# A change to a kernel

A Trainium2 kernel in raw Bass. Each change is traced through the code before it is run; then its result is given, and at the end why.

## The inputs

From the reference program:

~~~python
kernel_name = 'mk_dlrm_tower_d1_rec_r8_79d60f'
~~~

The reference program's inputs, by name, type and shape:

~~~text
dense_ctx: float32 [2048, 16]
ids: int32 [2048, 40]
tbl_0: float32 [125000, 32]
tbl_1: float32 [12500, 32]
tbl_2: float32 [1250, 32]
tbl_3: float32 [125000, 32]
tbl_4: float32 [125000, 32]
tbl_5: float32 [1000, 32]
tbl_6: float32 [125000, 32]
tbl_7: float32 [1250, 32]
tbl_8: float32 [1250, 32]
tbl_9: float32 [12500, 32]
tbl_10: float32 [1000, 32]
tbl_11: float32 [1000, 32]
tbl_12: float32 [12500, 32]
tbl_13: float32 [125000, 32]
tbl_14: float32 [1000, 32]
tbl_15: float32 [1250, 32]
tbl_16: float32 [1250, 32]
tbl_17: float32 [125000, 32]
tbl_18: float32 [125000, 32]
tbl_19: float32 [1250, 32]
tbl_20: float32 [1000, 32]
tbl_21: float32 [1000, 32]
tbl_22: float32 [12500, 32]
tbl_23: float32 [1000, 32]
tbl_24: float32 [1250, 32]
tbl_25: float32 [12500, 32]
tbl_26: float32 [12500, 32]
tbl_27: float32 [1250, 32]
tbl_28: float32 [12500, 32]
tbl_29: float32 [1000, 32]
tbl_30: float32 [1000, 32]
tbl_31: float32 [1000, 32]
tbl_32: float32 [1000, 32]
tbl_33: float32 [1250, 32]
tbl_34: float32 [1000, 32]
tbl_35: float32 [1000, 32]
tbl_36: float32 [1000, 32]
tbl_37: float32 [1000, 32]
tbl_38: float32 [1000, 32]
tbl_39: float32 [1000, 32]
W_top1: float32 [32, 512]
b_top1: float32 [512]
W_top2: float32 [512, 256]
b_top2: float32 [256]
W_top3: float32 [256, 1]
L0_rec_W: float32 [780, 32, 32]
L0_rec_dense_w: float32 [780, 16]
L0_rec_dense_b: float32 [16]
L0_rec_gamma: float32 [16]
L0_rec_beta: float32 [16]
~~~

## The kernel

This version passes the check below. Parts that the changes do not touch are left out, as marked.

~~~python
from contextlib import ExitStack
import concourse.bass as bass
from concourse import mybir
F32 = mybir.dt.float32
F32R = mybir.dt.float32r
F16 = mybir.dt.float16
BF16 = mybir.dt.bfloat16
I32 = mybir.dt.int32
ALU = mybir.AluOpType
ACT = mybir.ActivationFunctionType
AX_X = mybir.AxisListType.X
P = 128
BATCH = 2048
FIELDS = 40
E = 32
D = 16
CH = 256
NCH = BATCH // CH
BT = CH // P
R = P // E
NC = FIELDS // R
H1, H2 = 512, 256
K1 = H1 // P
K2 = H2 // P
LN_EPS = 1e-3
GROUPS = [(c, a, R if a < c else R - 1) for c in range(NC) for a in range(c + 1)]
NG = len(GROUPS)
TILE0 = [sum(n for _, _, n in GROUPS[:g]) for g in range(NG + 1)]
NT = TILE0[-1]
STEP_START = [c * (c + 1) // 2 for c in range(NC + 1)]
LOOKED = 2
SMALL = (5, 10, 11, 14, 20, 21, 23, 29)
ORDER = SMALL + tuple(f for f in range(FIELDS) if f not in SMALL)
TABLE = 1000
KT = 8
KP = TABLE // KT
HT = KT // 2
FETCHED = NC - LOOKED
T_SLOTS = 3
Q_SLOTS = 3
XT_SLOT = [0, 1, 2, 3, 0, 1, 2, 0, 1, 3]
XT_SLOTS = max(XT_SLOT) + 1
ROW_SLOTS = 4
LAG = 2
W_PIECES = [(0, 3), (3, 5), (5, 7), (7, 9), (9, 10)]
STAGED = 3
W_TILES = [(TILE0[STEP_START[c0]], TILE0[STEP_START[c1]]) for c0, c1 in W_PIECES]
DOUBLE_AT = {4: 5, 10: 6, 16: 7, 22: 8, 32: 9}
LOOK_AT = {33 + t: (0, t) for t in range(KT)} | {42 + t: (1, t) for t in range(KT)}
MASK_AT = {g - 1: at for g, at in LOOK_AT.items()}
TURN_AT = {40: 0, 49: 1, 51: 2, 0: 3, 3: 4, 9: 5, 15: 6, 21: 7, 28: 8, 31: 9}
HIGH_AT = {g + 1: c for g, c in TURN_AT.items()}
AHEAD = 3
TOWER_AT = {5: "sum", 17: "turn", 18: 0, 19: 1, 20: 2, 23: 3, 24: "wide0", 26: "wide1", 27: "last"}
NORM_AT = 7
def build(nc, ids, small_ids, iota_in, ctx_in, W_in, dw_in, w1_in, w2_in, w3_in, b2_in, rows_in, ident_in, sel_in, *rest):
    tables, out = rest[:FIELDS], rest[FIELDS]
    with ExitStack() as ctx:
        def sb(name, shape, dt):
            return ctx.enter_context(nc.sbuf_tensor(name, shape, dt))
        def sem(name):
            return ctx.enter_context(nc.semaphore(name))
# ... lines 63 to 66 left out
        xt = sb("xt", [P, XT_SLOTS, CH], F32)
        rows = sb("rows", [P, ROW_SLOTS, BT, P], F32)
        parts = sb("parts", [P, 2, 2, CH], F32R)
        ids_all = sb("ids_all", [P, NCH, FETCHED * R * BT], I32)
        look_w = sb("look_w", [P, KT, 3, P], BF16)
        iota = sb("iota", [P, KT], F32)
        ident = sb("ident", [P, P], F32)
# ... lines 74 to 76 left out
        w2 = sb("w2", [P, K1, H2], F32)
# ... lines 78 to 85 left out
        hid1 = sb("hid1", [P, K1, CH], F32)
        hid2 = sb("hid2", [P, K2, CH], F32)
        h_parts = hid2[:, 0, :]
        y_sb = zct[0:1, :]
        masks = hid1[:, :, :].rearrange("p k b -> p (k b)").bitcast(BF16).rearrange("p (s c) -> p s c", s=2)
        ids16 = hid2[:, :, :].rearrange("p k b -> p (k b)").bitcast(F16)
        raw_tables = [x[:, :, :].rearrange("p k b -> p (k b)") for x in (hid1, w2)]
        raw_ids = xt[0:NCH * LOOKED * R, 0, :].bitcast(I32)
        part_ids = xt[0:NCH * LOOKED * R, 1, 0:CH // 2].bitcast(F16)
        flat_q = q_buf[:, :, :, :].rearrange("p g r b -> p (g r b)")
        flat_dw = dw[:, :, :].rearrange("p t d -> p (t d)")
        w_raw = []
# ... lines 98 to 106 left out
        t_ps = ctx.enter_context(nc.psum_tensor("t_ps", [P, T_SLOTS, R, CH], F32))
        side_ps = ctx.enter_context(nc.psum_tensor("side_ps", [P, 2, CH], F32))
        h_ps = ctx.enter_context(nc.psum_tensor("h_ps", [P, CH], F32))
        turn_ps = side_ps[:, 0, :]
        tower_ps = side_ps[:, 1, :]
        tables_split = nc.dram_tensor("tables_split", [LOOKED, P, KT * 3 * P], BF16, kind="Internal").ap()
        ids_small = nc.dram_tensor("ids_small", [NCH * LOOKED, R * CH], F16, kind="Internal").ap()
        x_spill = nc.dram_tensor("x_spill", [2, 2, E, R, CH], F32, kind="Internal").ap()
        ids_in = sem("ids_in")
        consts_in = sem("consts_in")
        ident_loaded, dw_loaded = sem("ident_loaded"), sem("dw_loaded")
        raw_in = [sem(f"raw_in{n}") for n in range(len(W_PIECES))]
        w_high_ready, w_split = sem("w_high_ready"), sem("w_split")
        w_top_ready, w_low_ready = sem("w_top_ready"), sem("w_low_ready")
        w_in = [sem(f"w_in{n}") for n in range(len(W_PIECES))]
        neg_made, zc_filled, h_cleared, look_cleared = (sem("neg_made"), sem("zc_filled"), sem("h_cleared"),
                                                        sem("look_cleared"))
        tables_in = [sem(f"tables_in{n}") for n in range(LOOKED)]
        tables_high, tables_rest, tables_mid = sem("tables_high"), sem("tables_rest"), sem("tables_mid")
        tables_low = sem("tables_low")
        tables_out = [sem(f"tables_out{n}") for n in range(LOOKED)]
        iota_loaded, small_in, small_ready, small_out = (sem("iota_loaded"), sem("small_in"), sem("small_ready"),
                                                         sem("small_out"))
        ids16_loaded, mask_ready, looked_up = sem("ids16_loaded"), sem("mask_ready"), sem("looked_up")
        half_loaded = [sem(f"half_loaded{n}") for n in range(2)]
        gathered = [sem(f"gathered{n}") for n in range(ROW_SLOTS)]
        turned, xt_ready, high_ready = sem("turned"), sem("xt_ready"), sem("high_ready")
        less_high, parts_ready = sem("less_high"), sem("parts_ready")
# ... lines 135 to 141 left out
        y_taken, y_stored = sem("y_taken"), sem("y_stored")
        block = ctx.enter_context(nc.Block())
        NORM_STEPS = 8
        PER_SLOT = FETCHED // ROW_SLOTS * R * BT * 16
        def by_part(c):
            return raw_tables[c][0:KP, :].rearrange("p (r t e) -> p r t e", r=R, t=KT)
        def split_tables(s):
            return look_w[0:KP, :, s, :].rearrange("p t (r e) -> p r t e", r=R)
        @block.sync
        def _(sp):
            def load_ctx(k):
                sp.dma_start(zc[:, :, D:2 * D], ctx_in[k]).then_inc(ctx_loaded, 16)
            def store_y(k):
                sp.wait_ge(y_taken, k + 1)
                sp.dma_start(out[k * CH:(k + 1) * CH, :].rearrange("b o -> o b"), y_sb).then_inc(y_stored, 16)
            def send_block(k, c):
                m, n = c % 2, k * NC + c
                sp.wait_ge(parts_ready, n + 1)
                if n >= 2:
                    sp.wait_ge(x_stacked[m], 32 * (n // 2))
                for r in range(R):
                    sp.dma_start(x_spill[m, :, :, r, :].rearrange("s e b -> e s b"),
                                 parts[E * r:E * r + E, m, :, :].bitcast(F32)).then_inc(spilled[m], 16)
            def stack_block(k, c):
                m, n = c % 2, k * NC + c
                sp.wait_ge(spilled[m], R * 16 * (n // 2 + 1))
                if k:
                    last_use = STEP_START[NC - 1] + c
                    sp.wait_ge(multiplied, (k - 1) * NG + last_use + 1)
                for half in range(2):
                    sp.dma_start(x_a[64 * half:64 * half + 64, c, :, :].bitcast(F32),
                                 x_spill[m].rearrange("s e r b -> (s e) r b")).then_inc(x_stacked[m], 16)
            def load_ids16(k, c):
                n = k * LOOKED + c
                if n:
                    sp.wait_ge(mask_ready, n * KT)
                if k > 1:
                    sp.wait_ge(lay3, k - 1)
                sp.dma_start(ids16, ids_small[n:n + 1, :].to_broadcast([P, R * CH])).then_inc(ids16_loaded, 16)
            def load_half(k, c, h):
                n = k * LOOKED + c
                if n == 1:
                    sp.wait_ge(tables_out[0], 16)
                sp.wait_ge(looked_up, (n - 1) * KT + HT * (h + 1))
                sp.dma_start(look_w[:, HT * h:HT * h + HT, :, :],
                             tables_split[c, :, HT * 3 * P * h:HT * 3 * P * (h + 1)]
                             .rearrange("p (t s c) -> p t s c", t=HT, s=3)).then_inc(half_loaded[h], 16)
            sp.dma_start(ids_all[:, :, :], ids).then_inc(ids_in, 16)
            sp.dma_start(raw_ids, small_ids).then_inc(small_in, 16)
            for c in reversed(range(LOOKED)):
                for r in range(R):
                    sp.dma_start(raw_tables[c][0:KP, r * KT * E:(r + 1) * KT * E],
                                 tables[ORDER[R * c + r]].rearrange("(p t) e -> p (t e)", t=KT))\
                      .then_inc(tables_in[c], 16)
            sp.dma_start(iota[:, :], iota_in).then_inc(iota_loaded, 16)
            sp.dma_start(ident[:, :], ident_in).then_inc(ident_loaded, 16)
            def load_raw(n):
                t0, t1 = W_TILES[n]
                sp.dma_start(w_raw[n], W_in[:, t0 * E:t1 * E]).then_inc(raw_in[n], 16)
            def keep_tables(c):
                sp.wait_ge(tables_low, LOOKED - c)
                sp.dma_start(tables_split[c], look_w[:, :, :, :].rearrange("p t s c -> p (t s c)"))\
                  .then_inc(tables_out[c], 16)
            def load_w(n):
                t0, t1 = W_TILES[n]
                sp.wait_ge(w_split, n + 1)
                if n >= STAGED:
                    for m in range(STAGED):
                        sp.wait_ge(w_in[m], 128)
                size = (t1 - t0) * E
                for q in range(P // E):
                    for part in range(2):
                        sp.dma_start(w_a[64 * part:64 * part + E, t0 * P + q * size:t0 * P + (q + 1) * size].bitcast(F32),
                                     w_stage[n][E * q:E * q + E, part, :].bitcast(F32)).then_inc(w_in[n], 16)
            for n in (0, 1, 2, 4):
                load_raw(n)
            sp.wait_ge(small_ready, 1)
            sp.dma_start(ids_small.rearrange("n (r b) -> (n r) b", r=R), part_ids).then_inc(small_out, 16)
            keep_tables(1)
            sp.wait_ge(small_out, 16)
            load_ids16(0, 0)
            load_w(0)
            sp.wait_ge(w_split, 3)
            load_raw(3)
            keep_tables(0)
            load_w(1)
            load_half(0, 1, 0)
            load_ids16(0, 1)
            load_half(0, 1, 1)
            send_block(0, 0)
            stack_block(0, 0)
            load_w(2)
            load_w(3)
            sp.dma_start(dw[:, :, :], dw_in).then_inc(dw_loaded, 16)
            load_w(4)
            send_block(0, 1)
            send_block(0, 2)
            stack_block(0, 1)
            stack_block(0, 2)
            for n in range(STAGED, len(W_PIECES)):
                sp.wait_ge(w_in[n], 128)
# ... lines 243 to 247 left out
            for k in range(NCH):
                for c in range(NC):
                    if c == 8 and k + 1 < NCH:
                        load_ids16(k + 1, 0)
                    if c == 8 and k:
                        store_y(k - 1)
                    if c >= AHEAD:
                        send_block(k, c)
                        stack_block(k, c)
                    if c == 5 and k + 1 < NCH:
                        load_half(k + 1, 0, 0)
                        load_half(k + 1, 0, 1)
                if k:
                    sp.wait_ge(y_stored, 16 * k)
                    load_ctx(k)
                if k + 1 < NCH:
                    load_half(k + 1, 1, 0)
                    load_ids16(k + 1, 1)
                    load_half(k + 1, 1, 1)
                    send_block(k + 1, 0)
                    stack_block(k + 1, 0)
                    send_block(k + 1, 1)
                    send_block(k + 1, 2)
                    stack_block(k + 1, 1)
                    stack_block(k + 1, 2)
            store_y(NCH - 1)
            sp.wait_ge(y_stored, 16 * NCH)
        @block.gpsimd
        def _(pool):
            pool.wait_ge(ids_in, 16)
            for k in range(NCH):
                for j in range(FETCHED):
                    n = k * FETCHED + j
                    if n >= ROW_SLOTS:
                        pool.wait_ge(turned, n - ROW_SLOTS + 1)
                    for r in range(R):
                        for t in range(BT):
                            i = (R * j + r) * BT + t
                            pool.indirect_dma_start(
                                rows[:, j % ROW_SLOTS, t, E * r:E * r + E], None, tables[ORDER[R * (j + LOOKED) + r]],
                                bass.IndirectOffsetOnAxis(ids_all[:, k, i:i + 1], 0))\
                                .then_inc(gathered[j % ROW_SLOTS], 16)
            for m in range(ROW_SLOTS):
                pool.wait_ge(gathered[m], NCH * PER_SLOT)
        @block.scalar
        def _(act):
            copy = ACT.Copy
            def first_parts(k, c, first):
                if c < LOOKED:
                    act.wait_ge(looked_up, (k * LOOKED + c + 1) * KT)
                else:
                    act.wait_ge(turned, k * FETCHED + c - LOOKED + 1)
                before = [x for x in range(c) if XT_SLOT[x] == XT_SLOT[c]]
                if before:
                    act.wait_ge(multiplied, k * NG + STEP_START[before[-1] + 1])
                elif not first:
                    step = max(x for x in range(NC) if XT_SLOT[x] == XT_SLOT[c])
                    act.wait_ge(multiplied, k * NG - NG + STEP_START[step + 1])
                nc.scalar.activation(xt[:, XT_SLOT[c], :], turn_ps, copy).then_inc(xt_ready, 1)
                if not first or c >= 2:
                    act.wait_ge(spilled[c % 2], k * (NC // 2 * R * 16) + R * 16 * (c // 2))
                nc.scalar.activation(parts[:, c % 2, 0, :], turn_ps, copy).then_inc(high_ready, 1)
            def low_part(k, c):
                act.wait_ge(less_high, k * NC + c + 1)
                nc.scalar.activation(parts[:, c % 2, 1, :], turn_ps, copy).then_inc(parts_ready, 1)
            def split_w(n):
                act.wait_ge(raw_in[n], 16)
                nc.scalar.activation(w_stage[n][:, 0, :], w_raw[n], copy).then_inc(w_high_ready, 1)
            def double_w(c):
                cols = slice(TILE0[STEP_START[c]] * P, TILE0[STEP_START[c + 1]] * P)
                for n, (c0, c1) in enumerate(W_PIECES):
                    if c0 == c:
                        act.wait_ge(w_in[n], 128)
                nc.scalar.activation(w_a[E:2 * E, cols], w_a[0:E, cols].bitcast(F32), copy).then_inc(w_top_ready, 1)
            def take_h(k):
                act.wait_ge(summed, k * NG + NG)
                nc.scalar.activation(h_parts, h_ps[:, :], copy).then_inc(h_taken, 1)
            def tower(k, piece):
                if piece == "turn":
# ... lines 327 to 336 left out
                elif piece != "sum":
                    act.wait_ge(lay1, k * K1 + piece + 1)
                    nc.scalar.activation(hid1[:, piece, :], tower_ps, ACT.Relu).then_inc(act1, 1)
            def root(k):
                act.wait_ge(var_ready, k + 1)
                nc.scalar.activation(stat[:, 1, :], stat[:, 1, :], ACT.Sqrt).then_inc(dev_ready, 1)
            def chunk(k, first, last):
                for g in range(NG):
                    if g == LAG - 1 and not first:
                        take_h(k - 1)
                    if g in HIGH_AT and (HIGH_AT[g] >= AHEAD or not last):
                        c = HIGH_AT[g]
                        low_part(k if c >= AHEAD else k + 1, c)
                    if g in TOWER_AT and not first:
                        tower(k - 1, TOWER_AT[g])
                    if g == NORM_AT + 7 and not first:
                        root(k - 1)
                    if g in TURN_AT and (TURN_AT[g] >= AHEAD or not last):
                        c = TURN_AT[g]
                        first_parts(k if c >= AHEAD else k + 1, c, first and c >= AHEAD)
                    if g in DOUBLE_AT and first:
                        double_w(DOUBLE_AT[g])
            act.wait_ge(ident_loaded, 16)
            nc.scalar.activation(neg_ident[:, :], ident[:, :], copy, scale=-1.0).then_inc(neg_made, 1)
            act.wait_ge(small_in, 16)
            nc.scalar.activation(part_ids, raw_ids, copy).then_inc(small_ready, 1)
            for n, c in enumerate(reversed(range(LOOKED))):
                act.wait_ge(tables_in[c], R * 16)
                if n:
                    act.wait_ge(tables_out[c + 1], 16)
                else:
                    act.wait_ge(look_cleared, 1)
                nc.scalar.activation(split_tables(0), by_part(c), copy).then_inc(tables_high, 1)
                act.wait_ge(tables_rest, n + 1)
                nc.scalar.activation(split_tables(1), by_part(c), copy).then_inc(tables_mid, 1)
                for piece in ((0, 1, 2), (3, 4))[n]:
                    split_w(piece)
            for c in range(AHEAD):
                first_parts(0, c, True)
                low_part(0, c)
                for step in ((0, 1, 2), (3,), (4,))[c]:
                    double_w(step)
            chunk(0, True, False)
            act.wait_ge(consts_in, 16 * 6)
            with act.Fori(1, NCH - 1) as k:
                chunk(k, False, False)
# ... lines 383 to 388 left out
        def _(dve):
            def split_w(n):
                dve.wait_ge(w_high_ready, n + 1)
                nc.vector.tensor_tensor(w_stage[n][:, 1, :], w_raw[n], w_stage[n][:, 0, :].bitcast(F32),
                                        ALU.subtract).then_inc(w_split, 1)
            def double_w(c):
                cols = slice(TILE0[STEP_START[c]] * P, TILE0[STEP_START[c + 1]] * P)
                for n, (c0, c1) in enumerate(W_PIECES):
                    if c0 == c:
                        dve.wait_ge(w_in[n], 128)
                nc.vector.tensor_copy(w_a[96:P, cols], w_a[64:96, cols].bitcast(F32)).then_inc(w_low_ready, 1)
            def multiply(k, g, first):
# ... lines 401 to 412 left out
            def wide(ap):
                return ap.unsqueeze(2).to_broadcast([P, BT, D])
            def const(n):
                return row_consts[:, n, :].unsqueeze(1).to_broadcast([P, BT, D])
            def norm(k, n):
                def after(count):
                    dve.wait_ge(ln_step, k * NORM_STEPS + count)
                v = nc.vector
                total, var, inv = stat[:, 0, :], stat[:, 1, :], stat[:, 2, :]
                if n == 0:
                    dve.wait_ge(sum_ready, k + 1)
                    h = tower_ps[:, 0:BT * D].rearrange("p (t d) -> p t d", t=BT)
                    v.tensor_tensor(h_sb[:, :, :], h, const(0), ALU.add).then_inc(ln_step, 1)
                elif n == 1:
                    after(1)
                    v.tensor_reduce(total, h_sb[:, :, :], AX_X, ALU.add).then_inc(ln_step, 1)
                elif n == 2:
                    after(2)
                    v.tensor_scalar(total, total, 1.0 / D, None, ALU.mult).then_inc(ln_step, 1)
                elif n == 3:
                    after(3)
                    v.tensor_tensor(h_sb[:, :, :], h_sb[:, :, :], wide(total), ALU.subtract).then_inc(ln_step, 1)
                elif n == 4:
                    after(4)
                    v.tensor_tensor(sq[:, :, :], h_sb[:, :, :], h_sb[:, :, :], ALU.mult).then_inc(ln_step, 1)
                elif n == 5:
                    after(5)
                    v.tensor_reduce(var, sq[:, :, :], AX_X, ALU.add).then_inc(ln_step, 1)
                elif n == 6:
                    after(6)
                    v.tensor_scalar(var, var, 1.0 / D, LN_EPS, ALU.mult, ALU.add).then_inc(var_ready, 1)
                elif n == 7:
                    v.tensor_tensor(sq[:, :, :], h_sb[:, :, :], const(1), ALU.mult).then_inc(ln_step, 1)
                    dve.wait_ge(dev_ready, k + 1)
                    v.reciprocal(inv, var).then_inc(ln_step, 1)
                elif n == 8:
                    after(NORM_STEPS)
                    v.tensor_tensor(h_sb[:, :, :], sq[:, :, :], wide(inv), ALU.mult).then_inc(z_ready, 1)
                elif n == 9:
                    dve.wait_ge(z_ready, 2 * k + 1)
                    v.tensor_tensor(zc[:, :, 0:D], h_sb[:, :, :], const(2), ALU.add).then_inc(z_ready, 1)
            def make_mask(k, c, t):
                n = (k * LOOKED + c) * KT + t
                if t == 0:
                    dve.wait_ge(ids16_loaded, (k * LOOKED + c) * 16 + 16)
                if not isinstance(n, int) or n >= 2:
                    dve.wait_ge(looked_up, n - 1)
                nc.vector.tensor_scalar(masks[0:KP, t % 2, :], ids16[0:KP, :], iota[0:KP, t:t + 1], None,
                                        ALU.is_equal).then_inc(mask_ready, 1)
            def chunk(k, first, last):
                for g in range(NG):
                    multiply(k, g, first)
                    if NORM_AT <= g < NORM_AT + 10 and not first:
                        norm(k - 1, g - NORM_AT)
                    if g in MASK_AT and not last:
                        make_mask(k + 1, *MASK_AT[g])
                    if g in DOUBLE_AT and first:
                        double_w(DOUBLE_AT[g])
            nc.vector.memset(look_w[:, :, :, :], 0.0).then_inc(look_cleared, 1)
            nc.vector.memset(h_ps[:, :], 0.0).then_inc(h_cleared, 1)
            nc.vector.memset(zc[:, :, E:E + 1], 1.0).then_inc(zc_filled, 1)
            nc.vector.memset(zc[:, :, E + 1:P], 0.0).then_inc(zc_filled, 1)
            for n, c in enumerate(reversed(range(LOOKED))):
                dve.wait_ge(tables_high, n + 1)
                nc.vector.tensor_tensor(by_part(c), by_part(c), split_tables(0), ALU.subtract).then_inc(tables_rest, 1)
                dve.wait_ge(tables_mid, n + 1)
                nc.vector.tensor_tensor(split_tables(2), by_part(c), split_tables(1), ALU.subtract)\
                  .then_inc(tables_low, 1)
                if n == 0:
                    for piece in range(3):
                        split_w(piece)
            dve.wait_ge(iota_loaded, 16)
            dve.wait_ge(tables_low, LOOKED)
            for t in range(KT):
                make_mask(0, 0, t)
                if t in (3, 7):
                    split_w(3 + t // 4)
            for step in range(3):
                double_w(step)
            for t in range(KT):
                make_mask(0, 1, t)
            for step in range(3, 5):
                double_w(step)
            chunk(0, True, False)
            dve.wait_ge(consts_in, 16 * 6)
            with dve.Fori(1, NCH - 1) as k:
                chunk(k, False, False)
# ... lines 500 to 503 left out
        def _(pe):
            mm = nc.tensor.matmul
            def turn(k, c, first):
                j = c - LOOKED
                pe.wait_ge(gathered[j % ROW_SLOTS], k * PER_SLOT + (j // ROW_SLOTS + 1) * R * BT * 16)
                if not first or c >= 1:
                    pe.wait_ge(parts_ready, k * NC + c)
                for t in range(BT):
                    last = mm(turn_ps[:, P * t:P * t + P], rows[:, j % ROW_SLOTS, t, :], ident[:, :],
                              is_transpose=True, start=(t == 0), stop=False, skip_group_check=True)
                last.then_inc(turned, 1)
            def look_up(k, c, t, first):
                if t == 0 and not (first and c == 0):
                    pe.wait_ge(parts_ready, k * NC + c)
                if first and c == 0:
                    pe.wait_ge(tables_low, LOOKED)
                elif t % HT == 0:
                    pe.wait_ge(half_loaded[t // HT], (k * LOOKED + c) * 16)
                pe.wait_ge(mask_ready, (k * LOOKED + c) * KT + t + 1)
                for s in range(3):
                    for r in range(R):
                        last = mm(turn_ps[E * r:E * r + E, :], look_w[0:KP, t, s, E * r:E * r + E],
                                  masks[0:KP, t % 2, CH * r:CH * r + CH], start=(t == 0 and s == 0), stop=False,
                                  skip_group_check=True)
                last.then_inc(looked_up, 1)
            def take_high(k, c):
                pe.wait_ge(xt_ready, k * NC + c + 1)
                pe.wait_ge(high_ready, k * NC + c + 1)
                mm(turn_ps, neg_ident[:, :], parts[:, c % 2, 0, :], start=False, stop=True,
                   skip_group_check=True).then_inc(less_high, 1)
            def make_tiles(k, g, first):
                c, a, n = GROUPS[g]
                if g >= T_SLOTS:
                    pe.wait_ge(multiplied, k * NG + g - T_SLOTS + 1)
                elif not first:
                    before = max(x for x in range(NG) if x % T_SLOTS == g)
                    pe.wait_ge(multiplied, k * NG - NG + before + 1)
                if first and a == 0:
                    pe.wait_ge(w_top_ready, c + 1)
                    pe.wait_ge(w_low_ready, c + 1)
                if a == c:
                    pe.wait_ge(x_stacked[c % 2], k * (NC // 2 * 32) + 32 * (c // 2 + 1))
                for r in range(n):
                    tile = TILE0[g] + r
# ... lines 548 to 550 left out
            def sum_products(k, g):
                pe.wait_ge(multiplied, k * NG + g + 1)
                for r in range(GROUPS[g][2]):
                    last = mm(h_ps[E * r:E * r + D, :], dw[:, TILE0[g] + r, :], q_buf[:, g % Q_SLOTS, r, :],
                              start=(g == 0 or (g == 1 and r == R - 1)), stop=(g >= NG - 2),
                              skip_group_check=True)
                last.then_inc(summed, 1)
# ... lines 558 to 591 left out
            def tower_read(k, piece):
                if piece == "sum":
                    pe.wait_ge(ln_step, k * NORM_STEPS + 1)
                elif piece == "turn":
                    pe.wait_ge(zct_ready, k + 1)
                elif piece in ("wide0", "wide1"):
                    pe.wait_ge(act2, k * K2 + int(piece[-1]) + 1)
                elif piece == "last":
                    pe.wait_ge(y_taken, k + 1)
                else:
                    pe.wait_ge(act1, k * K1 + piece + 1)
            def chunk(k, first, last):
                for g in range(NG):
                    make_tiles(k, g, first)
                    if g >= LAG:
                        if g == LAG and first:
                            pe.wait_ge(dw_loaded, 16)
                        if g == LAG and not first:
                            pe.wait_ge(h_taken, k)
                        sum_products(k, g - LAG)
                    elif not first:
                        sum_products(k - 1, NG - LAG + g)
                    if g in HIGH_AT and (HIGH_AT[g] >= AHEAD or not last):
                        c = HIGH_AT[g]
                        take_high(k if c >= AHEAD else k + 1, c)
                    if g in TOWER_AT and not first:
                        turns = [x for x in HIGH_AT if x <= g and HIGH_AT[x] >= AHEAD]
                        pe.wait_ge(parts_ready, k * NC + (HIGH_AT[max(turns)] + 1))
                        tower(k - 1, TOWER_AT[g])
                    if g in TURN_AT and (TURN_AT[g] >= AHEAD or not last):
                        c = TURN_AT[g]
                        pieces = [x for x in TOWER_AT if x <= g]
                        if pieces and not first:
                            tower_read(k - 1, TOWER_AT[max(pieces)])
                        if c >= LOOKED:
                            turn(k if c >= AHEAD else k + 1, c, False)
                    if g in LOOK_AT and not last:
                        look_up(k + 1, *LOOK_AT[g], False)
            pe.wait_ge(ident_loaded, 16)
            pe.wait_ge(neg_made, 1)
            pe.wait_ge(zc_filled, 2)
            pe.wait_ge(h_cleared, 1)
            for c in range(AHEAD):
                if c < LOOKED:
                    for t in range(KT):
                        look_up(0, c, t, True)
                else:
                    turn(0, c, False)
                take_high(0, c)
# ... lines 641 to 645 left out
            for g in range(NG - LAG, NG):
                sum_products(NCH - 1, g)
            pe.wait_ge(h_taken, NCH)
            for piece in TOWER_AT.values():
                tower(NCH - 1, piece)
def kernel(**inputs):
    import numpy as np
    import concourse.bacc as bacc
    from concourse import mybir as mb
    from concourse.bass_utils import run_bass_kernel_spmd as run
    a = {n: np.ascontiguousarray(v) for n, v in inputs.items()}
    ids = a["ids"][:, ORDER[LOOKED * R:]].reshape(NCH, BT, P, FETCHED * R).transpose(2, 0, 3, 1)
    W, dense_w = a["L0_rec_W"], a["L0_rec_dense_w"]
    w_tiles = np.zeros((E, NT, R, E), W.dtype)
    dw_tiles = np.zeros((R, E, NT, D), dense_w.dtype)
# ... lines 661 to 672 left out
    rows = np.stack([a["L0_rec_dense_b"], a["L0_rec_gamma"], a["L0_rec_beta"]])
    arrays = {
        "ids": ids.reshape(P, NCH, FETCHED * R * BT),
        "small_ids": a["ids"][:, SMALL].reshape(NCH, CH, LOOKED * R).transpose(0, 2, 1).reshape(-1, CH),
        "iota": np.arange(P * KT, dtype=np.float32).reshape(P, KT),
        "dense_ctx": a["dense_ctx"].reshape(NCH, BT, P, D).transpose(0, 2, 1, 3),
        "W": np.concatenate([w_tiles[:, t0:t1].reshape(E, P // E, (t1 - t0) * E).transpose(1, 0, 2)
# ... lines 680 to 693 left out
    args = [nc.dram_tensor(n, v.shape, mb.dt.from_np(v.dtype), kind="ExternalInput").ap() for n, v in arrays.items()]
    out = nc.dram_tensor("out_y", (BATCH, 1), F32, kind="ExternalOutput").ap()
# ... lines 696 to 699 left out
~~~

## The check

Each version is built for the chip and then run in the instruction-level simulator with its race detector on. The run must end, and the outputs must be finite and agree with the reference within bounds. A version can fail by a data race, a semaphore race, a deadlock, NaN or inf, wrong values, a read of memory that it has not written, or a refusal by the build. The simulator fills memory that was never written with NaN and refuses most reads of bytes that still belong to an earlier tile.

## Change 1, to the kernel above

~~~diff
--- before.py
+++ after.py
@@ -28,31 +28,30 @@
 TILE0 = [sum(n for _, _, n in GROUPS[:g]) for g in range(NG + 1)]
 NT = TILE0[-1]
 STEP_START = [c * (c + 1) // 2 for c in range(NC + 1)]
-LOOKED = 2
-SMALL = (5, 10, 11, 14, 20, 21, 23, 29)
+SMALL = (5, 10, 11, 14)
 ORDER = SMALL + tuple(f for f in range(FIELDS) if f not in SMALL)
 TABLE = 1000
 KT = 8
 KP = TABLE // KT
-HT = KT // 2
-FETCHED = NC - LOOKED
+FETCHED = NC - 1
 T_SLOTS = 3
 Q_SLOTS = 3
 XT_SLOT = [0, 1, 2, 3, 0, 1, 2, 0, 1, 3]
 XT_SLOTS = max(XT_SLOT) + 1
-ROW_SLOTS = 4
+ROW_SLOT = [0, 1, 2, 3, 4, 0, 1, 2, 3]
+ROW_SLOTS = max(ROW_SLOT) + 1
 LAG = 2
 W_PIECES = [(0, 3), (3, 5), (5, 7), (7, 9), (9, 10)]
 STAGED = 3
 W_TILES = [(TILE0[STEP_START[c0]], TILE0[STEP_START[c1]]) for c0, c1 in W_PIECES]
 DOUBLE_AT = {4: 5, 10: 6, 16: 7, 22: 8, 32: 9}
-LOOK_AT = {33 + t: (0, t) for t in range(KT)} | {42 + t: (1, t) for t in range(KT)}
-MASK_AT = {g - 1: at for g, at in LOOK_AT.items()}
-TURN_AT = {40: 0, 49: 1, 51: 2, 0: 3, 3: 4, 9: 5, 15: 6, 21: 7, 28: 8, 31: 9}
+LOOK_AT = {38 + t: t for t in range(KT)}
+MASK_AT = {g - 1: t for g, t in LOOK_AT.items()}
+TURN_AT = {45: 0, 48: 1, 52: 2, 0: 3, 4: 4, 9: 5, 16: 6, 22: 7, 29: 8, 36: 9}
 HIGH_AT = {g + 1: c for g, c in TURN_AT.items()}
 AHEAD = 3
-TOWER_AT = {5: "sum", 17: "turn", 18: 0, 19: 1, 20: 2, 23: 3, 24: "wide0", 26: "wide1", 27: "last"}
-NORM_AT = 7
+TOWER_AT = {6: "sum", 19: "turn", 20: 0, 21: 1, 24: 2, 25: 3, 26: "wide0", 28: "wide1", 31: "last"}
+NORM_AT = 8
 def build(nc, ids, small_ids, iota_in, ctx_in, W_in, dw_in, w1_in, w2_in, w3_in, b2_in, rows_in, ident_in, sel_in, *rest):
     tables, out = rest[:FIELDS], rest[FIELDS]
     with ExitStack() as ctx:
@@ -89,9 +88,9 @@
         y_sb = zct[0:1, :]
         masks = hid1[:, :, :].rearrange("p k b -> p (k b)").bitcast(BF16).rearrange("p (s c) -> p s c", s=2)
         ids16 = hid2[:, :, :].rearrange("p k b -> p (k b)").bitcast(F16)
-        raw_tables = [x[:, :, :].rearrange("p k b -> p (k b)") for x in (hid1, w2)]
-        raw_ids = xt[0:NCH * LOOKED * R, 0, :].bitcast(I32)
-        part_ids = xt[0:NCH * LOOKED * R, 1, 0:CH // 2].bitcast(F16)
+        raw_tables = hid1[0:KP, :, :].rearrange("p k b -> p (k b)").rearrange("p (r t e) -> p r t e", r=R, t=KT)
+        raw_ids = xt[0:NCH * R, 0, :].bitcast(I32)
+        part_ids = xt[0:NCH * R, 1, 0:CH // 2].bitcast(F16)
         flat_q = q_buf[:, :, :, :].rearrange("p g r b -> p (g r b)")
         flat_dw = dw[:, :, :].rearrange("p t d -> p (t d)")
         w_raw = []
@@ -109,8 +108,7 @@
         h_ps = ctx.enter_context(nc.psum_tensor("h_ps", [P, CH], F32))
         turn_ps = side_ps[:, 0, :]
         tower_ps = side_ps[:, 1, :]
-        tables_split = nc.dram_tensor("tables_split", [LOOKED, P, KT * 3 * P], BF16, kind="Internal").ap()
-        ids_small = nc.dram_tensor("ids_small", [NCH * LOOKED, R * CH], F16, kind="Internal").ap()
+        ids_small = nc.dram_tensor("ids_small", [NCH, R * CH], F16, kind="Internal").ap()
         x_spill = nc.dram_tensor("x_spill", [2, 2, E, R, CH], F32, kind="Internal").ap()
         ids_in = sem("ids_in")
         consts_in = sem("consts_in")
@@ -119,16 +117,13 @@
         w_high_ready, w_split = sem("w_high_ready"), sem("w_split")
         w_top_ready, w_low_ready = sem("w_top_ready"), sem("w_low_ready")
         w_in = [sem(f"w_in{n}") for n in range(len(W_PIECES))]
-        neg_made, zc_filled, h_cleared, look_cleared = (sem("neg_made"), sem("zc_filled"), sem("h_cleared"),
-                                                        sem("look_cleared"))
-        tables_in = [sem(f"tables_in{n}") for n in range(LOOKED)]
+        neg_made, zc_filled, h_cleared = sem("neg_made"), sem("zc_filled"), sem("h_cleared")
+        tables_in = sem("tables_in")
         tables_high, tables_rest, tables_mid = sem("tables_high"), sem("tables_rest"), sem("tables_mid")
         tables_low = sem("tables_low")
-        tables_out = [sem(f"tables_out{n}") for n in range(LOOKED)]
         iota_loaded, small_in, small_ready, small_out = (sem("iota_loaded"), sem("small_in"), sem("small_ready"),
                                                          sem("small_out"))
         ids16_loaded, mask_ready, looked_up = sem("ids16_loaded"), sem("mask_ready"), sem("looked_up")
-        half_loaded = [sem(f"half_loaded{n}") for n in range(2)]
         gathered = [sem(f"gathered{n}") for n in range(ROW_SLOTS)]
         turned, xt_ready, high_ready = sem("turned"), sem("xt_ready"), sem("high_ready")
         less_high, parts_ready = sem("less_high"), sem("parts_ready")
@@ -142,9 +137,7 @@
         y_taken, y_stored = sem("y_taken"), sem("y_stored")
         block = ctx.enter_context(nc.Block())
         NORM_STEPS = 8
-        PER_SLOT = FETCHED // ROW_SLOTS * R * BT * 16
-        def by_part(c):
-            return raw_tables[c][0:KP, :].rearrange("p (r t e) -> p r t e", r=R, t=KT)
+        GATHERS = R * BT * 16
         def split_tables(s):
             return look_w[0:KP, :, s, :].rearrange("p t (r e) -> p r t e", r=R)
         @block.sync
@@ -171,37 +164,22 @@
                 for half in range(2):
                     sp.dma_start(x_a[64 * half:64 * half + 64, c, :, :].bitcast(F32),
                                  x_spill[m].rearrange("s e r b -> (s e) r b")).then_inc(x_stacked[m], 16)
-            def load_ids16(k, c):
-                n = k * LOOKED + c
-                if n:
-                    sp.wait_ge(mask_ready, n * KT)
+            def load_ids16(k):
+                if k:
+                    sp.wait_ge(mask_ready, k * KT)
                 if k > 1:
                     sp.wait_ge(lay3, k - 1)
-                sp.dma_start(ids16, ids_small[n:n + 1, :].to_broadcast([P, R * CH])).then_inc(ids16_loaded, 16)
-            def load_half(k, c, h):
-                n = k * LOOKED + c
-                if n == 1:
-                    sp.wait_ge(tables_out[0], 16)
-                sp.wait_ge(looked_up, (n - 1) * KT + HT * (h + 1))
-                sp.dma_start(look_w[:, HT * h:HT * h + HT, :, :],
-                             tables_split[c, :, HT * 3 * P * h:HT * 3 * P * (h + 1)]
-                             .rearrange("p (t s c) -> p t s c", t=HT, s=3)).then_inc(half_loaded[h], 16)
+                sp.dma_start(ids16, ids_small[k:k + 1, :].to_broadcast([P, R * CH])).then_inc(ids16_loaded, 16)
             sp.dma_start(ids_all[:, :, :], ids).then_inc(ids_in, 16)
             sp.dma_start(raw_ids, small_ids).then_inc(small_in, 16)
-            for c in reversed(range(LOOKED)):
-                for r in range(R):
-                    sp.dma_start(raw_tables[c][0:KP, r * KT * E:(r + 1) * KT * E],
-                                 tables[ORDER[R * c + r]].rearrange("(p t) e -> p (t e)", t=KT))\
-                      .then_inc(tables_in[c], 16)
+            for r in range(R):
+                sp.dma_start(hid1[0:KP, r, :], tables[ORDER[r]].rearrange("(p t) e -> p (t e)", t=KT))\
+                  .then_inc(tables_in, 16)
             sp.dma_start(iota[:, :], iota_in).then_inc(iota_loaded, 16)
             sp.dma_start(ident[:, :], ident_in).then_inc(ident_loaded, 16)
             def load_raw(n):
                 t0, t1 = W_TILES[n]
                 sp.dma_start(w_raw[n], W_in[:, t0 * E:t1 * E]).then_inc(raw_in[n], 16)
-            def keep_tables(c):
-                sp.wait_ge(tables_low, LOOKED - c)
-                sp.dma_start(tables_split[c], look_w[:, :, :, :].rearrange("p t s c -> p (t s c)"))\
-                  .then_inc(tables_out[c], 16)
             def load_w(n):
                 t0, t1 = W_TILES[n]
                 sp.wait_ge(w_split, n + 1)
@@ -217,26 +195,21 @@
                 load_raw(n)
             sp.wait_ge(small_ready, 1)
             sp.dma_start(ids_small.rearrange("n (r b) -> (n r) b", r=R), part_ids).then_inc(small_out, 16)
-            keep_tables(1)
             sp.wait_ge(small_out, 16)
-            load_ids16(0, 0)
+            load_ids16(0)
             load_w(0)
             sp.wait_ge(w_split, 3)
             load_raw(3)
-            keep_tables(0)
             load_w(1)
-            load_half(0, 1, 0)
-            load_ids16(0, 1)
-            load_half(0, 1, 1)
             send_block(0, 0)
             stack_block(0, 0)
             load_w(2)
+            send_block(0, 1)
             load_w(3)
             sp.dma_start(dw[:, :, :], dw_in).then_inc(dw_loaded, 16)
             load_w(4)
-            send_block(0, 1)
+            stack_block(0, 1)
             send_block(0, 2)
-            stack_block(0, 1)
             stack_block(0, 2)
             for n in range(STAGED, len(W_PIECES)):
                 sp.wait_ge(w_in[n], 128)
@@ -248,27 +221,21 @@
             for k in range(NCH):
                 for c in range(NC):
                     if c == 8 and k + 1 < NCH:
-                        load_ids16(k + 1, 0)
+                        load_ids16(k + 1)
                     if c == 8 and k:
                         store_y(k - 1)
                     if c >= AHEAD:
                         send_block(k, c)
                         stack_block(k, c)
-                    if c == 5 and k + 1 < NCH:
-                        load_half(k + 1, 0, 0)
-                        load_half(k + 1, 0, 1)
                 if k:
                     sp.wait_ge(y_stored, 16 * k)
                     load_ctx(k)
                 if k + 1 < NCH:
-                    load_half(k + 1, 1, 0)
-                    load_ids16(k + 1, 1)
-                    load_half(k + 1, 1, 1)
                     send_block(k + 1, 0)
                     stack_block(k + 1, 0)
                     send_block(k + 1, 1)
+                    stack_block(k + 1, 1)
                     send_block(k + 1, 2)
-                    stack_block(k + 1, 1)
                     stack_block(k + 1, 2)
             store_y(NCH - 1)
             sp.wait_ge(y_stored, 16 * NCH)
@@ -277,26 +244,27 @@
             pool.wait_ge(ids_in, 16)
             for k in range(NCH):
                 for j in range(FETCHED):
-                    n = k * FETCHED + j
-                    if n >= ROW_SLOTS:
-                        pool.wait_ge(turned, n - ROW_SLOTS + 1)
+                    slot = ROW_SLOT[j]
+                    before = [x for x in range(k * FETCHED + j) if ROW_SLOT[x % FETCHED] == slot]
+                    if before:
+                        pool.wait_ge(turned, before[-1] + 1)
                     for r in range(R):
                         for t in range(BT):
                             i = (R * j + r) * BT + t
                             pool.indirect_dma_start(
-                                rows[:, j % ROW_SLOTS, t, E * r:E * r + E], None, tables[ORDER[R * (j + LOOKED) + r]],
+                                rows[:, slot, t, E * r:E * r + E], None, tables[ORDER[R * (j + 1) + r]],
                                 bass.IndirectOffsetOnAxis(ids_all[:, k, i:i + 1], 0))\
-                                .then_inc(gathered[j % ROW_SLOTS], 16)
+                                .then_inc(gathered[slot], 16)
             for m in range(ROW_SLOTS):
-                pool.wait_ge(gathered[m], NCH * PER_SLOT)
+                pool.wait_ge(gathered[m], NCH * ROW_SLOT.count(m) * GATHERS)
         @block.scalar
         def _(act):
             copy = ACT.Copy
             def first_parts(k, c, first):
-                if c < LOOKED:
-                    act.wait_ge(looked_up, (k * LOOKED + c + 1) * KT)
+                if c == 0:
+                    act.wait_ge(looked_up, k * KT + KT)
                 else:
-                    act.wait_ge(turned, k * FETCHED + c - LOOKED + 1)
+                    act.wait_ge(turned, k * FETCHED + c)
                 before = [x for x in range(c) if XT_SLOT[x] == XT_SLOT[c]]
                 if before:
                     act.wait_ge(multiplied, k * NG + STEP_START[before[-1] + 1])
@@ -360,17 +328,13 @@
             nc.scalar.activation(neg_ident[:, :], ident[:, :], copy, scale=-1.0).then_inc(neg_made, 1)
             act.wait_ge(small_in, 16)
             nc.scalar.activation(part_ids, raw_ids, copy).then_inc(small_ready, 1)
-            for n, c in enumerate(reversed(range(LOOKED))):
-                act.wait_ge(tables_in[c], R * 16)
-                if n:
-                    act.wait_ge(tables_out[c + 1], 16)
-                else:
-                    act.wait_ge(look_cleared, 1)
-                nc.scalar.activation(split_tables(0), by_part(c), copy).then_inc(tables_high, 1)
-                act.wait_ge(tables_rest, n + 1)
-                nc.scalar.activation(split_tables(1), by_part(c), copy).then_inc(tables_mid, 1)
-                for piece in ((0, 1, 2), (3, 4))[n]:
-                    split_w(piece)
+            act.wait_ge(tables_in, R * 16)
+            nc.scalar.activation(split_tables(0), raw_tables, copy).then_inc(tables_high, 1)
+            split_w(0)
+            act.wait_ge(tables_rest, 1)
+            nc.scalar.activation(split_tables(1), raw_tables, copy).then_inc(tables_mid, 1)
+            for n in range(1, len(W_PIECES)):
+                split_w(n)
             for c in range(AHEAD):
                 first_parts(0, c, True)
                 low_part(0, c)
@@ -451,10 +415,10 @@
                 elif n == 9:
                     dve.wait_ge(z_ready, 2 * k + 1)
                     v.tensor_tensor(zc[:, :, 0:D], h_sb[:, :, :], const(2), ALU.add).then_inc(z_ready, 1)
-            def make_mask(k, c, t):
-                n = (k * LOOKED + c) * KT + t
+            def make_mask(k, t):
+                n = k * KT + t
                 if t == 0:
-                    dve.wait_ge(ids16_loaded, (k * LOOKED + c) * 16 + 16)
+                    dve.wait_ge(ids16_loaded, k * 16 + 16)
                 if not isinstance(n, int) or n >= 2:
                     dve.wait_ge(looked_up, n - 1)
                 nc.vector.tensor_scalar(masks[0:KP, t % 2, :], ids16[0:KP, :], iota[0:KP, t:t + 1], None,
@@ -465,32 +429,27 @@
                     if NORM_AT <= g < NORM_AT + 10 and not first:
                         norm(k - 1, g - NORM_AT)
                     if g in MASK_AT and not last:
-                        make_mask(k + 1, *MASK_AT[g])
+                        make_mask(k + 1, MASK_AT[g])
                     if g in DOUBLE_AT and first:
                         double_w(DOUBLE_AT[g])
-            nc.vector.memset(look_w[:, :, :, :], 0.0).then_inc(look_cleared, 1)
             nc.vector.memset(h_ps[:, :], 0.0).then_inc(h_cleared, 1)
             nc.vector.memset(zc[:, :, E:E + 1], 1.0).then_inc(zc_filled, 1)
             nc.vector.memset(zc[:, :, E + 1:P], 0.0).then_inc(zc_filled, 1)
-            for n, c in enumerate(reversed(range(LOOKED))):
-                dve.wait_ge(tables_high, n + 1)
-                nc.vector.tensor_tensor(by_part(c), by_part(c), split_tables(0), ALU.subtract).then_inc(tables_rest, 1)
-                dve.wait_ge(tables_mid, n + 1)
-                nc.vector.tensor_tensor(split_tables(2), by_part(c), split_tables(1), ALU.subtract)\
-                  .then_inc(tables_low, 1)
-                if n == 0:
-                    for piece in range(3):
-                        split_w(piece)
+            dve.wait_ge(tables_high, 1)
+            nc.vector.tensor_tensor(raw_tables, raw_tables, split_tables(0), ALU.subtract).then_inc(tables_rest, 1)
+            split_w(0)
+            dve.wait_ge(tables_mid, 1)
+            nc.vector.tensor_tensor(split_tables(2), raw_tables, split_tables(1), ALU.subtract).then_inc(tables_low, 1)
+            split_w(1)
+            split_w(2)
             dve.wait_ge(iota_loaded, 16)
-            dve.wait_ge(tables_low, LOOKED)
+            dve.wait_ge(tables_low, 1)
             for t in range(KT):
-                make_mask(0, 0, t)
-                if t in (3, 7):
-                    split_w(3 + t // 4)
+                make_mask(0, t)
+                if t in (2, 4):
+                    split_w(2 + t // 2)
             for step in range(3):
                 double_w(step)
-            for t in range(KT):
-                make_mask(0, 1, t)
             for step in range(3, 5):
                 double_w(step)
             chunk(0, True, False)
@@ -504,22 +463,21 @@
         def _(pe):
             mm = nc.tensor.matmul
             def turn(k, c, first):
-                j = c - LOOKED
-                pe.wait_ge(gathered[j % ROW_SLOTS], k * PER_SLOT + (j // ROW_SLOTS + 1) * R * BT * 16)
+                slot = ROW_SLOT[c - 1]
+                uses = ROW_SLOT.count(slot), ROW_SLOT[:c].count(slot)
+                pe.wait_ge(gathered[slot], k * (uses[0] * GATHERS) + uses[1] * GATHERS)
                 if not first or c >= 1:
                     pe.wait_ge(parts_ready, k * NC + c)
                 for t in range(BT):
-                    last = mm(turn_ps[:, P * t:P * t + P], rows[:, j % ROW_SLOTS, t, :], ident[:, :],
+                    last = mm(turn_ps[:, P * t:P * t + P], rows[:, slot, t, :], ident[:, :],
                               is_transpose=True, start=(t == 0), stop=False, skip_group_check=True)
                 last.then_inc(turned, 1)
-            def look_up(k, c, t, first):
-                if t == 0 and not (first and c == 0):
-                    pe.wait_ge(parts_ready, k * NC + c)
-                if first and c == 0:
-                    pe.wait_ge(tables_low, LOOKED)
-                elif t % HT == 0:
-                    pe.wait_ge(half_loaded[t // HT], (k * LOOKED + c) * 16)
-                pe.wait_ge(mask_ready, (k * LOOKED + c) * KT + t + 1)
+            def look_up(k, t, first):
+                if t == 0 and not first:
+                    pe.wait_ge(parts_ready, k * NC)
+                if first:
+                    pe.wait_ge(tables_low, 1)
+                pe.wait_ge(mask_ready, k * KT + t + 1)
                 for s in range(3):
                     for r in range(R):
                         last = mm(turn_ps[E * r:E * r + E, :], look_w[0:KP, t, s, E * r:E * r + E],
@@ -623,18 +581,18 @@
                         pieces = [x for x in TOWER_AT if x <= g]
                         if pieces and not first:
                             tower_read(k - 1, TOWER_AT[max(pieces)])
-                        if c >= LOOKED:
+                        if c:
                             turn(k if c >= AHEAD else k + 1, c, False)
                     if g in LOOK_AT and not last:
-                        look_up(k + 1, *LOOK_AT[g], False)
+                        look_up(k + 1, LOOK_AT[g], False)
             pe.wait_ge(ident_loaded, 16)
             pe.wait_ge(neg_made, 1)
             pe.wait_ge(zc_filled, 2)
             pe.wait_ge(h_cleared, 1)
             for c in range(AHEAD):
-                if c < LOOKED:
+                if c == 0:
                     for t in range(KT):
-                        look_up(0, c, t, True)
+                        look_up(0, t, True)
                 else:
                     turn(0, c, False)
                 take_high(0, c)
@@ -654,7 +612,7 @@
     from concourse import mybir as mb
     from concourse.bass_utils import run_bass_kernel_spmd as run
     a = {n: np.ascontiguousarray(v) for n, v in inputs.items()}
-    ids = a["ids"][:, ORDER[LOOKED * R:]].reshape(NCH, BT, P, FETCHED * R).transpose(2, 0, 3, 1)
+    ids = a["ids"][:, ORDER[R:]].reshape(NCH, BT, P, FETCHED * R).transpose(2, 0, 3, 1)
     W, dense_w = a["L0_rec_W"], a["L0_rec_dense_w"]
     w_tiles = np.zeros((E, NT, R, E), W.dtype)
     dw_tiles = np.zeros((R, E, NT, D), dense_w.dtype)
@@ -673,7 +631,7 @@
     rows = np.stack([a["L0_rec_dense_b"], a["L0_rec_gamma"], a["L0_rec_beta"]])
     arrays = {
         "ids": ids.reshape(P, NCH, FETCHED * R * BT),
-        "small_ids": a["ids"][:, SMALL].reshape(NCH, CH, LOOKED * R).transpose(0, 2, 1).reshape(-1, CH),
+        "small_ids": a["ids"][:, SMALL].reshape(NCH, CH, R).transpose(0, 2, 1).reshape(-1, CH),
         "iota": np.arange(P * KT, dtype=np.float32).reshape(P, KT),
         "dense_ctx": a["dense_ctx"].reshape(NCH, BT, P, D).transpose(0, 2, 1, 3),
         "W": np.concatenate([w_tiles[:, t0:t1].reshape(E, P // E, (t1 - t0) * E).transpose(1, 0, 2)
~~~

### Trace

1. The diff, hunk by hunk.
 - Constants: `LOOKED` and `HT` go, `SMALL` has 4 fields, `FETCHED` is 9, `ROW_SLOT=[0,1,2,3,4,0,1,2,3]` gives 5 row slots. LOOK, MASK, TURN, TOWER and NORM positions move.
 - Views: `raw_tables` is one view of `hid1`. `raw_ids` and `part_ids` cover 32 partitions of `xt`. `ids_small` is [8,1024]. `tables_split` goes.
 - Semaphores: `look_cleared`, `tables_out` and `half_loaded` go. `tables_in` is single.
 - SP: `keep_tables` and `load_half` go, and sends and stacks are reordered.
 - Pool, `turn`: slots and counts follow `ROW_SLOT`.
 - ACT and DVE prologues: one table group is split, the `look_w` memset goes, and `split_w` calls move.
 - PE: look-up only for c=0. Host: ids are split at `R`.

2. Space. `rows` grows by 1024 B and `ids_all` from 2048 to 2304 B. The total:
 - `w_a` 210·128·4=107520, `x_a` 40960, `dw` 13440, `q_buf` 12288 (shapes inferred from use);
 - `xt` 4096, `rows` 5120, `parts` 4096, `ids_all` 2304, `look_w` 6144, `iota` 32, identities 1024;
 - `w1` 2048, `w2` 4096, `hid1` 4096, `hid2` 2048, `zc` and `zct` 2048, small tensors about 552.

 The sum is about 211912 B against about 208 KiB (224 minus 16 KiB, the Trainium skill's SBUF page). It fits by about 1 KiB, but several declarations are left out, so this is an estimate.

3. Does removing the memset leave unwritten `look_w` bytes that are read? `look_up` reads `look_w[0:KP, t, s, E*r:E*r+E]`. `split_tables(s)` for s=0,1,2 covers partitions 0..124, all t and all 128 columns. Partitions 125..127 were read only by `keep_tables`, now gone.

4. Table split. The four loads fill `hid1[0:125, r, :]`, 256 = 8·32 elements each, and the view [125,4,8,32] matches. ACT waits `tables_in` 64 and writes high, DVE subtracts after `tables_high`, ACT writes mid after `tables_rest`, and DVE writes low after `tables_mid`. PE's `tables_low` 1 therefore covers all three writes. `masks` overlays `hid1`, and the first mask follows `dve.wait_ge(tables_low, 1)`, which itself follows ACT's last read.

5. Can the prologue lock? ACT does `split_w(0)` before waiting `tables_rest`; DVE issues rest before its own `split_w(0)`. DVE then reaches `w_split` 3, SP loads raw piece 3, and ACT's `split_w(3)` proceeds. DVE masks 0..2 need `looked_up` only up to 1. Then `t in (2,4)` gives pieces 3 and 4, each once. SP's `load_w(3)` needs `w_split` 4, reached after mask 2. The moved `send_block(0,1)` needs `parts_ready` 2. ACT gets there after `w_in[0]`, already issued, and `turned` 1, whose gather waits for nothing from SP beyond `ids_in`.

6. Small ids. ACT reads `raw_ids` before it overwrites xt slot 0. Could `first_parts(0,1)` overwrite slot 1 while SP's DMA reads `part_ids`? It waits `turned` 1, then back through `parts_ready` 1, `looked_up` 8, masks and `ids16_loaded`, issued after `sp.wait_ge(small_out, 16)`. Ordered.

7. Row slots. n=0..4 have no earlier use; n=5 waits `turned` 1; n=8 (slot 3) waits 4. Chunk 1: n=9 waits 6, n=12 waits 9, n=13 (slot 4) waits 5. PE turn for c=1 waits 128·1 on slot 0 and for c=6 waits 256; c=5 on slot 4 waits 128. In chunk k slot 0 adds k·256 and slot 4 adds k·128. The last chunk ends at 2048 and 1024, matching Pool's closing waits. Each semaphore has only one use's eight DMAs in flight, and the full count is awaited. Turns run c=1..9 per chunk, in gather order. Index i peaks at 71 of 72.

8. Look-ups and masks. Chunk k+1's mask t is at g=37+t and its look-up at 38+t. Mask n waits `looked_up` n-1, which is look-up n-2, the last reader of its slot. Is mask 0 free to overwrite `hid1` while the tower reads it? Its `looked_up` wait is already met. DVE has just run `multiply(k,37)`, whose product comes from tiles PE issues after wide1 at 28; matmuls complete in program order by the skill's TensorE page. Multiply's wait lines are left out. A printed chain also reaches it: `ids16_loaded` follows SP's `wait_ge(lay3, k)` for tower k-1, and `last` is behind the hid1 readers. Chunk 0 has no tower.

9. `ids16` on `hid2`. `load_ids16(k+1)` waits `mask_ready` 8(k+1) and `lay3` k, so old masks and the old tower are through. `take_h` next writes `hid2` after `summed` of the whole chunk; PE queues those sums after look-up 7, which waited for all eight masks.

10. The shared `side_ps` bank. TURN sits at 0,4,9,16,22,29,36 and HIGH one later; towers at 6,19,20,21,24,25,26,28,31. None falls between a turn and its high step. The tower at 6 waits `parts_ready` 10k+5, at 19 10k+7, at 24 10k+8, at 31 10k+9: the latest low read each time. In return the turn at 9 waits `ln_step`, at 22 `act1` for piece 1, at 29 `act2` for wide1, at 36 `y_taken`. Look-up at 38 waits `parts_ready` 10(k+1), after low part 9 at 37. Turn c=1 at 48 waits 10(k+1)+1, after high at 46.

11. c=0 at 45: ACT waits `looked_up` 8(k+2); PE does look-up 7 later in that same g without needing ACT, since `turn` is skipped. High is at 46. No cycle.

12. `xt` reuse. c=0 waits multiplied 55k+36, c=1 at 48 waits 55k+45, c=2 waits 55k+28, c=3 waits the whole former chunk. All are at earlier groups. Turns 3..9 precede step starts 6,10,15,21,28,36,45.

13. SP order. `stack_block(k+1,1)` now precedes `send_block(k+1,2)`, waiting multiplied 55k+47. The send is needed by `first_parts(k+1,4)` at g=4 of the next chunk, so no cycle. For c=8, SP waits `lay3` and `y_taken` from g=31, while `x_stacked` is needed at g=44. In the prologue `first_parts(0,4)` needs send 2, which waits for `parts_ready` 3 and for a stack already issued.

14. Norm: steps run g=8..17, `root` at 15 after variance at 14. DVE's step 7 at 15 waits `dev_ready`; ACT's first later turn is 16. The tower transpose at 19 follows step 9 at 17. The epilogue uses the full range, though its lines are partly left out.

15. Host: `ORDER[R:]` has 36 fields, and `small_ids` becomes [32,256], with row n·4+r as `ids_small` expects. Tables `ORDER[R*(j+1)+r]` agree. The weight packing by `ORDER` is left out and unchanged.

16. Weighing: no fault is found in printed lines. The riskiest access is the mask write over `hid1`, closed by the `ids16_loaded` and `lay3` chain. The remaining doubts are the tight space estimate and hidden tower waits. The forecast is a pass.

Verdict before the run: it passes the check (chance of passing: 87 in 100).

### Result

The version passed the check.

## Why change 1 passed

A near version failed with a data race:

~~~text
RaceCondition: Single-core race (core 0)
WRITE(look_w) without proper synchronization with prior op WRITE(look_w) which is DVE instruction #1, but this WRITE is only synchronized with DVE instructions through #0.
Prior Instruction I-3199 : DVE Memset out=[dt.uint32@look_w_set:[[1536, 128], [1, 1536]]] mode=Const constant=0  update:S[look_cleared]++1
Current Instruction I-2780 : ACT Activation wait:S[tables_in]>=64 out=[dt.bfloat16@look_w_set:[[3072, 125], [32, 4], [384, 8], [1, 32]]] in=[dt.float32@hid1_set:[[1024, 125], [1, 1024]], 0, 1, 0] func=ActivationFunctionType.Copy  update:S[tables_high]++1
~~~

From that version to this one:

~~~diff
--- before.py
+++ after.py
@@ -118,6 +118,5 @@
         w_top_ready, w_low_ready = sem("w_top_ready"), sem("w_low_ready")
         w_in = [sem(f"w_in{n}") for n in range(len(W_PIECES))]
-        neg_made, zc_filled, h_cleared, look_cleared = (sem("neg_made"), sem("zc_filled"), sem("h_cleared"),
-                                                        sem("look_cleared"))
+        neg_made, zc_filled, h_cleared = sem("neg_made"), sem("zc_filled"), sem("h_cleared")
         tables_in = sem("tables_in")
         tables_high, tables_rest, tables_mid = sem("tables_high"), sem("tables_rest"), sem("tables_mid")
@@ -434,5 +433,4 @@
                     if g in DOUBLE_AT and first:
                         double_w(DOUBLE_AT[g])
-            nc.vector.memset(look_w[:, :, :, :], 0.0).then_inc(look_cleared, 1)
             nc.vector.memset(h_ps[:, :], 0.0).then_inc(h_cleared, 1)
             nc.vector.memset(zc[:, :, E:E + 1], 1.0).then_inc(zc_filled, 1)
~~~

The pass could most easily have broken at the first write of `look_w`. The change drops `act.wait_ge(look_cleared, 1)`, so ACT's high copy waits only for `act.wait_ge(tables_in, R * 16)`, which counts the four loads into `hid1` and says nothing about DVE.

This is safe because the same change removes `nc.vector.memset(look_w[:, :, :, :], 0.0)`, leaving ACT's copy as the first writer.

The near version kept the memset. Its message names exactly that pair: DVE Memset I-3199, with `update:S[look_cleared]++1`, and ACT Activation I-2780, with only `wait:S[tables_in]>=64`. Both write `look_w`. The kernel before the change kept them apart by the `look_cleared` wait.

The zeros are not missed. `split_tables(0)`, `(1)` and `(2)` write partitions 0 to 124, every t and all 128 columns. `look_up` reads only `look_w[0:KP, ...]`, with KP = 125. The full-tile reader, `keep_tables`, is gone.

The three writes then reach PE through `tables_high`, `tables_rest`, `tables_mid` and `tables_low`.

The message supplies the rule: a write over another engine's earlier write needs a wait that covers it. The Trainium skill's architecture page likewise says engines run in parallel and synchronize only through semaphores.

The trace in hindsight. Steps 3 and 4 decided it: every `look_w` byte that is read has a writer, and the semaphore chain covers the three pieces. Step 3 asked only about unwritten bytes; it did not ask what the dropped `look_cleared` wait had ordered, which is the near version's fault. 

Step 2 rested on inferred shapes, among them `w1`, `x_a` and the small tensors; the build's acceptance settles the fit, not the exact total of 211912 B. Steps 8, 10 and 14 leaned partly on left-out `multiply` and tower lines, and step 15 on left-out weight packing. The passing run settles these doubts for the simulator only; no chip run is shown.

To carry over. When a change removes a cross-engine wait together with the write it ordered, check that the write is gone too, and that the remaining writers cover every byte still read.
